# A change to a kernel

A Trainium2 kernel in raw Bass. Each change is traced through the code before it is run; then its result is given, and at the end why.

## The inputs

The reference program's inputs, by name, type and shape:

~~~text
x: float32 [4, 512, 512]
fside_BxSxS_0: float32 [4, 512, 512]
cond_512: float32 [4, 128]
L0_cond_w: float32 [512]
L0_cond_u: float32 [512]
L0_attn_Wq: float32 [512, 512]
L0_attn_Wk: float32 [512, 512]
L0_attn_Wv: float32 [512, 512]
L0_attn_Wg: float32 [512, 512]
L0_attn_Wo: float32 [512, 512]
L0_attn_gamma: float32 [512]
L0_attn_beta: float32 [512]
L0_cond2_w: float32 [512]
L0_cond2_u: float32 [512]
L0_ffn_gate_weight: float32 [16, 512]
L0_ffn_e_score_correction_bias: float32 [16]
L0_ffn_gate_proj: float32 [16, 352, 512]
L0_ffn_up_proj: float32 [16, 352, 512]
L0_ffn_down_proj: float32 [16, 512, 352]
L0_ffn_shared_gate_w: float32 [704, 512]
L0_ffn_shared_up_w: float32 [704, 512]
L0_ffn_shared_down_w: float32 [512, 704]
L1_cond_w: float32 [512]
L1_cond_u: float32 [512]
L1_attn_W_in: float32 [2192, 512]
L1_attn_W_theta: float32 [32, 512]
L1_attn_W_lambda: float32 [16, 512]
L1_attn_W_out: float32 [512, 1024]
L1_attn_B_bias: float32 [1, 64]
L1_attn_C_bias: float32 [1, 64]
L1_attn_A_log: float32 [16]
L1_attn_D_param: float32 [16]
L1_attn_dt_bias: float32 [16]
L1_cond2_w: float32 [512]
L1_cond2_u: float32 [512]
L1_ffn_gate_w: float32 [2048, 512]
L1_ffn_up_w: float32 [2048, 512]
L1_ffn_down_w: float32 [512, 2048]
~~~

## The kernel

This version passes the check below. Parts that the changes do not touch are left out, as marked.

~~~python
from contextlib import ExitStack
import concourse.bass as bass
from concourse import mybir
import numpy as np
F32 = mybir.dt.float32
F32R = mybir.dt.float32r
BF16 = mybir.dt.bfloat16
U32 = mybir.dt.uint32
ALU = mybir.AluOpType
ACT = mybir.ActivationFunctionType
AX = mybir.AxisListType
P = 128
NB, T, D = 4, 512, 512
NC = D // P
NT = T // P
# ... lines 16 to 21 stand in the diff
GUW, DW = 2 * NC * P, D
TOPK = 6
SLOTS = 256
NTL = (NB * T * TOPK + NE * (SLOTS - 1)) // SLOTS
CAP = NB * T
# ... lines 27 to 37 left out
    def __init__(self, sem, per, unit=1, before=0):
        self.sem, self.per, self.unit, self.before = sem, per, unit, before
    def at(self, b, k):
        return (b * self.per + k + self.before) * self.unit
def constant_table():
    parts = {}
    eye = np.eye(P)
    parts["ident"] = eye
    parts["ones"] = np.ones((P, P))
    parts["avg_d"] = np.full((P, P), 1.0 / D)
    parts["shift"] = np.eye(P, k=1)
# ... lines 49 to 58 stand in the diff
        rope[m, m + SN // 2] = 1.0
    parts["rope"] = rope
    parts["avg_n"] = np.full((P, SN), 1.0 / SN)
    parts["avg_h"] = np.full((P, SN), 1.0 / SH)
    parts["tri"] = np.triu(np.ones((P, P)))
    parts["low16"] = np.tile(np.tril(np.ones((NE, NE)), -1).reshape(1, -1), (P, 1))
    parts["low4"] = np.tile(np.tril(np.ones((4, 4)), -1).reshape(1, -1), (P, 1))
    expert = np.arange(NE)
    parts["ebase"] = np.tile(expert * CAP - 1.0, (P, 1))
    parts["eidx"] = np.tile(expert, (P, 1))
    parts["cidx"] = np.tile(np.arange(TOPK), (P, 1))
    parts["jidx"] = np.tile(np.arange(NTL), (P, 1))
    parts["tokid"] = np.arange(NB * NT) * P + np.arange(P)[:, None]
    parts["eps"] = np.tile(np.array([[1e-5, 1.1920929e-07, 1.0, 0.0]]), (P, 1))
    at, n = {}, 0
    for k, v in parts.items():
        at[k] = (n, v.shape[1])
        n += v.shape[1]
    return at, np.concatenate(list(parts.values()), 1).astype(np.float32)
def value_selectors():
    selv = np.zeros((P, GK, HPC, GK), np.float32)
    for h in range(HPC):
        for v in range(GK):
            selv[h * GK + v, v, h, :] = 1.0
    return selv.reshape(P, -1)
def expert_rows():
    sel = np.zeros((3, NE, NE * EI), np.float32)
    for e in range(NE):
        sel[:, e, e * EI:(e + 1) * EI] = 1.0
    return sel.reshape(3 * NE, -1)
# ... lines 89 to 94 stand in the diff
    d_gu = nc.dram_tensor("scratch_gu", [NE, P, 2 * NC, EI], F32, kind="Internal").ap()
    d_ids = nc.dram_tensor("scratch_ids", [NE * CAP, 1], U, kind="Internal").ap()
    d_y = nc.dram_tensor("scratch_y", [NTL * SLOTS, D], F32, kind="Internal").ap()
    ctx = ExitStack()
    with ctx:
        def sb(name, cols, parts=P):
            return ctx.enter_context(nc.sbuf_tensor("sb_" + name, [parts, cols], F32))
        def ev(name, per, unit=1, before=0):
            return Event(ctx.enter_context(nc.semaphore(name)), per, unit, before)
        def series(name, steps, once=False):
            sem = ctx.enter_context(nc.semaphore(name))
            return [Event(sem, 0 if once else steps, 1, i) for i in range(steps)]
        banks = [ctx.enter_context(nc.psum_tensor(f"bank{i}", [P, 512], F32)) for i in range(8)]
        def bank(i, rows=P):
            return banks[i][0:rows, :]
        passed = ctx.enter_context(nc.semaphore("passed"))
        def hold(eng):
            eng.sem_inc(passed, 1)
        const = sb("const", ctab.shape[1])
        def cst(name, rows=P):
            a, n = cat[name]
            return const[0:rows, a:a + n]
        eps_ln, eps_rms, one = (const[:, cat["eps"][0] + i:cat["eps"][0] + i + 1] for i in range(3))
        xT = sb("xT", NC * T)
        hT = sb("hT", NC * T)
# ... lines 120 to 122 left out
        def carve(n, parts=P):
            pos[0] += n
            return small[0:parts, pos[0] - n:pos[0]]
        wu = carve(LAYERS * 2 * NC)
# ... lines 127 to 133 left out
        gb = carve(2 * NC)
        gate_bias = carve(NE)
        comb = carve(NT * NE)
        gwT = carve(NC * NE)
# ... lines 138 to 153 left out
        NTK = NT * TOPK
# ... lines 155 to 159 left out
        tile_tab = comb.bitcast(U), gwT.bitcast(U)
        WCOLS = 17408
        work = sb("work", WCOLS)
        def w(a, n, parts=P):
            assert a + n <= WCOLS, (a, n)
            return work[0:parts, a:a + n]
# ... lines 166 to 176 stand in the diff
        setup_pe, wo_beta = series("setup_pe", 2, once=True)
        setup_act, wo_scaled = series("setup_act", 2, once=True)
# ... lines 179 to 198 left out
        prep_a = ev("prep_a", 0)
        prep_q = ev("prep_q", 0)
# ... lines 201 to 217 stand in the diff
        h1_ready, m_mask, m_slot = series("row_dve", 3)
        ln_cent = ev("ln_cent", NC)
# ... lines 220 to 298 left out
        def ch(ap, c):
            return ap[:, c * T:(c + 1) * T]
        def r3(ap, n):
            return ap.rearrange("p (a n) -> p a n", n=n)
# ... lines 303 to 324 stand in the diff
        zeros = inter[1][:, 0:NE * CAP // P]
        ekp, eup = (R[2][:, i * 1024:(i + 1) * 1024] for i in range(2))
        nf2, nb2 = (R[3][:, i * 1024:(i + 1) * 1024] for i in range(2))
        fmin_e, fmin_u = small2[:, 4 * T:5 * T], w(16896, T)
        fch = [big[:, 11264 + s * T:11264 + (s + 1) * T] for s in range(2)]
        egu = [w(a, 2 * NC * EC * P).rearrange("p (a o) -> p a o", o=EC * P) for a in (10240, 0, 3584)]
        edn = [w(a, EC * D) for a in (13312, 6656, 8192)]
        hg = [r3(big[:, a:a + 2 * D], D) for a in (768, 9408)]
        yo = [w(14848 + s * 1024, 1024) for s in range(2)]
        xt = [r3(xT[:, s * 1024:(s + 1) * 1024], SLOTS) for s in range(2)]
        einter = [hT[:, s * 768:(s + 1) * 768] for s in range(2)]
        esg = big[:, 0:768]
        NIN, NQV = 4, 3
# ... lines 338 to 406 left out
        block = ctx.enter_context(nc.Block())
# ... lines 408 to 419 stand in the diff
                    sp.wait_ge(r_done.sem, r_done.at(m - 2, 1))
                sp.dma_start(fch[m % 2], A["fT"][b][c]).then_inc(ld_f[m % 2].sem, 16)
            def lay_out(e):
                n = 0
                while n < EI:
                    t, at = divmod(ST * P + e * EI + n, P)
                    k = min(P - at, EI - n)
                    src = A["moe_w"][t][:, 0:GUW].rearrange("p (a o) -> p a o", o=P)[:, :, at:at + k]
                    sp.dma_start(d_gu[e][:, :, n:n + k], src).then_inc(relaid.sem, 16)
                    n += k
            pieces = sum((ST * P + (e + 1) * EI - 1) // P - (ST * P + e * EI) // P + 1 for e in range(NE))
# ... lines 431 to 441 stand in the diff
                b, _, c = pair_of(m)
                sp.wait_ge(r_done.sem, r_done.at(m, 1))
                for g in range(2):
                    sp.dma_start(d_r[b, g][:, c, :], ch(R[g], c)).then_inc(st_r[m % 2].sem, 16)
            def load_prep(i):
                if i >= NIN:
                    sp.wait_ge(prep_q.sem, i - NIN + 1)
                sp.dma_start(pin[i % NIN], A["w_fq"][i] if i < NFQ else A["w_mx"][i - NFQ])\
                  .then_inc(prep_ld[i % NIN].sem, 16)
            def store_prep(i):
                s = i % 2
                sp.wait_ge(prep_c.sem, i + 1)
                if i < NFQ:
                    dst = scratch_fq[i // 4][:, :, (i % 4) * P:(i % 4 + 1) * P]
                else:
                    k = i - NFQ
                    dst = scratch_mx[k // 12][(k // 4) % 3][:, :, (k % 4) * P:(k % 4 + 1) * P]
                sp.dma_start(dst, r3(pt_[s], P)).then_inc(prep_st[s].sem, 16)
# ... lines 460 to 488 left out
            for b in range(NB):
                if b + 1 < NB:
                    if b:
                        sp.wait_ge(st_x1.sem, st_x1.at(b - 1, 1))
                    sp.dma_start(r3(X1[(b + 1) % 2], T), A["xT"][b + 1]).then_inc(ld_x.sem, 16)
                m0 = NC * (b + 1)
# ... lines 495 to 503 stand in the diff
                    sp.dma_start(d_h[b * T + t * P:b * T + (t + 1) * P, :], hrow[t % 2])\
# ... lines 505 to 551 left out
            for b in range(NB):
# ... lines 553 to 564 left out
                for ib in range(FB):
# ... lines 566 to 568 left out
                    elif ib == 1:
# ... lines 570 to 577 left out
            sp.dma_start(out[NB - 1], r3(X2[(NB - 1) % 2][:, :], T)).then_inc(stored.sem, 16)
# ... lines 579 to 641 stand in the diff
                for k in range(NC):
                    pe.wait_ge(ln_cent.sem, ln_cent.at(b, k + 1))
                    for oc in range(NC):
                        mm = pe.matmul(bank(OB[oc]), wo[:, k, oc * P:(oc + 1) * P], ch(yT, k),
# ... lines 646 to 648 left out
                    if k == 0:
                        for q in range(NC):
                            pe.wait_ge(ln_sq.sem, ln_sq.at(b, q + 1))
                            mm = pe.matmul(bank(6), cst("avg_d"), ch(ysq, q), start=(q == 0), stop=(q == NC - 1))
                        mm.then_inc(ln_var.sem, 1)
            def route_and_share(b):
# ... lines 655 to 675 left out
                for j in range(ST):
                    for which, event, free in ((0, m_gate, m_silu), (1, m_up, m_prod)):
                        if j:
                            pe.wait_ge(free.sem, free.at(b, j))
                        for k in range(NC):
                            a = (which * NC + k) * P
                            mm = pe.matmul(bank(4 + which), shw[j][:, a:a + P], ch(h1, k),
                                           start=(k == 0), stop=(k == NC - 1))
                        mm.then_inc(event.sem, 1)
                    if j == 1:
                        pe.wait_ge(m_mask.sem, m_mask.at(b, 1))
                        pe.matmul(bank(7)[:, 64:128], cst("tri"), rk[:, 448:512], start=True, stop=True)
                        pe.matmul(bank(7)[:, 128:192], cst("ones"), rk[:, 448:512], start=True, stop=True)\
                          .then_inc(m_pref.sem, 1)
# ... lines 690 to 706 stand in the diff
                for c in range(NC):
# ... lines 708 to 711 left out
            def expert_x(j):
                pe.wait_ge(e_rows[j % 2].sem, 32 * (j // 2 + 1))
                for s in range(2):
                    if j:
                        pe.wait_ge(e_xt.sem, e_xt.at(j - 1, s + 1))
                    for c in range(NC):
                        mm = pe.transpose(bank(XB[s])[:, c * P:(c + 1) * P], hg[j % 2][:, s, c * P:(c + 1) * P], idn)
# ... lines 719 to 776 left out
            for b in range(NB):
# ... lines 778 to 788 left out
                for i in range(NT * 4):
                    k, m = i // 4, (2, 3, 0, 1)[i % 4]
                    if i == 2:
# ... lines 792 to 797 left out
                        pe.matmul(bank(5, SN), cst("avg_h", SH), dtt, start=True, stop=True).then_inc(s_dtavg.sem, 1)
# ... lines 799 to 973 left out
        def ratio_exps(act, m, second):
# ... lines 975 to 977 left out
            else:
                act.wait_ge(r_min.sem, r_min.at(m, 1))
                act.activation(ekp[:, T:2 * T], fmin_e, ACT.Exp)
                act.activation(eup[:, T:2 * T], fmin_u, ACT.Exp).then_inc(r_exp.sem, 1)
        @block.scalar
        def _(act):
# ... lines 984 to 990 stand in the diff
            act.activation(dec0, dec0, ACT.Exp, scale=-1.0).then_inc(setup_act.sem, 1)
# ... lines 992 to 998 stand in the diff
                for n in steps:
                    if n % 3 == 0:
# ... lines 1001 to 1033 stand in the diff
                act.wait_ge(ln_var.sem, ln_var.at(b, 1))
                act.activation(sdv, bank(6), ACT.Sqrt, bias=eps_ln).then_inc(ln_sd.sem, 1)
                for c in range(NC):
                    act.wait_ge(x1a.sem, x1a.at(b, c + 1))
                    act.activation(ch(h1, c), ch(X1[b % 2], c), ACT.Sigmoid).then_inc(sig1.sem, 1)
                act.wait_ge(m_logit.sem, m_logit.at(b, 1))
                act.activation(comb, bank(7)[:, 0:NT * NE], ACT.Sigmoid).then_inc(m_score.sem, 1)
                for t in range(NT):
# ... lines 1042 to 1044 left out
                    act.activation(hrow[t % 2], bank(4 + t % 2), ACT.Copy).then_inc(m_hrow.sem, 1)
# ... lines 1046 to 1074 left out
            def expert_y(j):
                for s in range(2):
# ... lines 1077 to 1081 left out
                    act.activation(yo[j % 2][:, s * D:(s + 1) * D], bank(s), ACT.Copy).then_inc(e_y.sem, 1)
            expert_xt(0)
            for j in range(NTL):
# ... lines 1085 to 1097 left out
                for i in prep_tiles(j - 1):
# ... lines 1099 to 1101 left out
                    act.activation(pt_[i % 2], bank(7), ACT.Copy).then_inc(prep_c.sem, 1)
# ... lines 1103 to 1105 left out
            def sigmoid2(b, k):
                act.wait_ge(x2_ready.sem, x2_ready.at(b, k + 1))
                act.activation(tile_of(hT, k), tile_of(X2[b % 2], k), ACT.Sigmoid).then_inc(sig2.sem, 1)
            for k in range(NT):
                sigmoid2(0, k)
            for b in range(NB):
                act.wait_ge(s_proj.sem, s_proj.at(b, 1))
                act.activation(vt, bank(2)[64:64 + SH, :], ACT.Copy).then_inc(s_raw.sem, 1)
# ... lines 1114 to 1117 left out
                act.activation(lamt, bank(2)[96:96 + SH, :], ACT.Sigmoid).then_inc(s_th.sem, 1)
# ... lines 1119 to 1148 left out
                def normalise(k):
                    act.wait_ge(s_yr.sem, s_yr.at(b, k + 1))
                    act.activation(Yt[k % 2], Yt[k % 2], ACT.Copy, scale=ss[:, 2:3]).then_inc(s_yn.sem, 1)
# ... lines 1152 to 1156 left out
                for k in range(NT):
# ... lines 1158 to 1168 left out
                    act.activation(ss[:, 1:2], ss[:, 0:1], ACT.Sqrt, bias=eps_rms, scale=1.0 / DI).then_inc(s_yss.sem, 1)
                normalise(NT - 1)
                y_evacuate(NT - 1)
                for k in range(NT):
                    act.wait_ge(x3_ready.sem, x3_ready.at(b, k + 1))
                    act.activation(tile_of(hT, k), tile_of(X2[b % 2], k), ACT.Sigmoid).then_inc(sig3.sem, 1)
                for i in range(FB * NT + 1):
                    if b + 1 < NB and i >= 8 and i % 2 == 0 and i < 16:
                        sigmoid2(b + 1, (i - 8) // 2)
                    if i < NT:
                        act.wait_ge(f_tq.sem, f_tq.at(b, i + 1))
                        act.activation(xqT[:, :, i * P:(i + 1) * P], r3(bank(6), P), ACT.Copy).then_inc(f_xT.sem, 1)
# ... lines 1181 to 1185 left out
                    if i:
# ... lines 1187 to 1189 left out
                            act.wait_ge(f_down.sem, f_down.at(b, ib - 1))
                        act.activation(hqT[ib % 2][:, :, t * P:(t + 1) * P], r3(bank(6), P), ACT.Copy)\
# ... lines 1192 to 1210 stand in the diff
                for i in range(NTK):
                    tk = b * NT + i // TOPK
# ... lines 1213 to 1216 left out
            for j in range(NTL):
# ... lines 1218 to 1220 left out
                elif j:
# ... lines 1222 to 1269 left out
        def _(dve):
            tt, ts, stt = dve.tensor_tensor, dve.tensor_scalar, dve.scalar_tensor_tensor
            def bcast(ap, n):
                return ap.unsqueeze(2).to_broadcast([ap.shape[0], ap.shape[1], n])
# ... lines 1274 to 1311 left out
            def ratio_step(r):
# ... lines 1313 to 1316 left out
                if step % 3 == 0:
                    done = r_exp if step == 0 else r_exp2
                    dve.wait_ge(done.sem, done.at(m, 1))
# ... lines 1320 to 1323 left out
                    for a in range(2):
                        src = ekp[:, a * T:(a + 1) * T]
# ... lines 1326 to 1352 left out
            def gate0(b):
                for c in range(NC):
                    dve.wait_ge(sig0.sem, sig0.at(b, c + 1))
                    q = tt(ch(hT, c), ch(hT, c), ch(R[0], c), ALU.mult)
                q.then_inc(h0_ready.sem, 1)
            ratio_start(0)
            for r in range(24):
                if r == 21:
# ... lines 1361 to 1382 stand in the diff
                dve.wait_ge(ln_sd.sem, ln_sd.at(b, 1))
# ... lines 1384 to 1386 left out
                for oc in range(NC):
                    dve.wait_ge(o_done.sem, o_done.at(b, oc + 1))
                    tt(ch(ysq, oc), bank(OB[oc]), sdv, ALU.mult)
                    dve.drain()
                    stt(out=ch(x, oc), in0=ch(ysq, oc), scalar=wob[:, oc:oc + 1], in1=ch(x, oc),
# ... lines 1392 to 1397 left out
            def route(b):
                sc = comb
                sfc, pr, grp, gcm, grk = rk[:, 64:128], rk[:, 128:224], rk[:, 224:240], rk[:, 240:304], rk[:, 304:320]
                gcm2, rnk, wsum, mask = rk[:, 320:384], rk[:, 384:448], rk[:, 512:520], rk[:, 448:512]
# ... lines 1402 to 1412 left out
                def ranks(val, n, c1, c2, low, rank):
                    v3 = r3(val, n)
                    others = v3.unsqueeze(2).to_broadcast([P, NT, n, n])
                    own = v3.unsqueeze(3).to_broadcast([P, NT, n, n])
# ... lines 1417 to 1433 left out
                ts(mask, rnk, TOPK - 0.5, None, ALU.is_lt).then_inc(m_mask.sem, 1)
# ... lines 1435 to 1457 left out
            def place(b):
# ... lines 1459 to 1469 left out
                dst = sel_slot[:, b * NTK:(b + 1) * NTK]
# ... lines 1471 to 1474 left out
                dve.tensor_copy(slot_u[b % 2], dst).then_inc(m_slot.sem, 1)
                dve.drain()
            def tile_tables():
# ... lines 1478 to 1505 left out
                NALL = NB * NTK
                dims = [P, NALL, NE]
                own, off, phys = rk[:, 1024:1024 + NALL * NE], rk[:, 512:512 + NALL], rk[:, 640:640 + NALL]
# ... lines 1509 to 1520 left out
            def pads(i):
                dve.memset(egu[i][:, :, EI:EC * P], 0.0)
                dve.memset(edn[i][:, 2 * D:3 * D], 0.0).then_inc(e_pad[i].sem, 1)
            for b in range(NB):
# ... lines 1525 to 1547 left out
                for oc in range(NC):
                    tt(ch(x, oc), ch(x, oc), bank(oc), ALU.add).then_inc(x1b.sem, 1)
# ... lines 1550 to 1557 left out
            def block_scales(i):
                dve.wait_ge(prep_ld[i % NIN].sem, 16 * (i // NIN + 1))
                src, amx = pin[i % NIN], pamx[i % NQV]
# ... lines 1561 to 1574 left out
            def round_blocks(i):
                v, m, amx = pv[i % NQV], pm[i % NQV], pamx[i % NQV]
                dve.wait_ge(prep_a.sem, i + 1)
                if i < NFQ:
# ... lines 1579 to 1582 left out
                    stt(out=r3(pq[i % 2], P), in0=r3(v, P), scalar=MAGIC, in1=bcast(amx[:, 4:8], P),
                        op0=ALU.subtract, op1=ALU.mult).then_inc(prep_q.sem, 1)
                else:
# ... lines 1586 to 1592 left out
                    tt(r3(pq[i % 2], QB), r3(v, QB), bcast(amx[:, 16:32], QB), ALU.mult).then_inc(prep_q.sem, 1)
# ... lines 1594 to 1610 left out
            def weigh(b, k):
# ... lines 1612 to 1623 left out
                dve.sem_inc(y_sum.sem, 1)
# ... lines 1625 to 1629 left out
            def gate2(b, k):
# ... lines 1631 to 1633 left out
                tt(tile_of(hT, k), tile_of(hT, k), tile_of(R[2], k), ALU.mult).then_inc(h2_ready.sem, 1)
# ... lines 1635 to 1641 left out
            for b in range(NB):
# ... lines 1643 to 1645 left out
                stt(out=nab, in0=vt, scalar=-1.0, in1=vt, op0=ALU.mult, op1=ALU.min).then_inc(s_v.sem, 1)
# ... lines 1647 to 1708 left out
                tt(r3(dend, SH), r3(csl, SH), tm[:, :, 2, :], ALU.subtract).then_inc(s_tmc.sem, 1)
# ... lines 1710 to 1717 left out
                for k in range(NT):
                    def differences(g):
# ... lines 1720 to 1722 left out
                        tt(r3(Md[:, g % 2, :], P), r3(bank(5 + g % 2), P),
                           bcast(tm[:, k, 2, g * 4:(g + 1) * 4], P), ALU.subtract).then_inc(s_diff.sem, 1)
# ... lines 1725 to 1775 left out
                for k in range(NT):
# ... lines 1777 to 1781 left out
                    tt(tile_of(hT, k), tile_of(hT, k), tile_of(R[3], k), ALU.mult).then_inc(h_tile.sem, 1)
# ... lines 1783 to 1811 left out
                for oc in range(NC):
                    x = ch(X2[b % 2], oc)
                    tt(x, x, bank(oc), ALU.add).then_inc(x4_ready.sem, 1)
# ... lines 1815 to 1860 left out
def kernel(**inputs):
# ... lines 1862 to 1865 left out
    A = {k: nc.dram_tensor(k, list(v.shape), F32, kind="ExternalInput").ap() for k, v in arrays.items()}
# ... lines 1867 to 1872 left out
~~~

## The check

Each version is built for the chip and then run in the instruction-level simulator with its race detector on. The run must end, and the outputs must be finite and agree with the reference within bounds. A version can fail by a data race, a semaphore race, a deadlock, NaN or inf, wrong values, a read of memory that it has not written, or a refusal by the build. The simulator fills memory that was never written with NaN and refuses most reads of bytes that still belong to an earlier tile.

## Change 1, to the kernel above

~~~diff
--- before.py
+++ after.py
@@ -16,6 +16,7 @@
 LAYERS = 4
 GH, GK = 16, 32
 HPC = P // GK
+NL, NLM = 7, 4
 NE, EI, NSH = 16, 352, 2
 ST = -(-NSH * EI // P)
 MT = ST + NE * EI // P
@@ -49,10 +50,12 @@
     edge = np.zeros((P, P))
     edge[P - 1, 0] = 1.0
     parts["edge"] = edge
-    red = np.zeros((P, 15, HPC))
-    for h in range(HPC):
-        red[h * GK:(h + 1) * GK, 7, h] = 1.0
-    parts["red"] = red.reshape(P, -1)
+    head = np.arange(P) // GK
+    parts["own_head"] = (head[:, None] == head).astype(np.float32)
+    for i in range(NLM):
+        row, at, size = np.arange(P), np.arange(P // 2), 1 << i
+        parts[f"pairs{i}"] = ((row[:, None] // (2 * size) == at // size) &
+                              (row[:, None] % (2 * size) < size)).astype(np.float32)
     rope = np.zeros((P, SN))
     for m in range(SN // 2):
         rope[m + SN // 2, m] = -1.0
@@ -89,6 +92,8 @@
 def build(nc, A, out, scratch_fq, scratch_mx):
     cat, ctab = constant_table()
     U = mybir.dt.uint32
+    d_wo = nc.dram_tensor("scratch_wo", [P, NC * D], F32, kind="Internal").ap()
+    d_gb = nc.dram_tensor("scratch_gb", [P, 2 * NC], F32, kind="Internal").ap()
     d_x = nc.dram_tensor("scratch_x", [NB, P, NC, T], F32, kind="Internal").ap()
     d_h = nc.dram_tensor("scratch_h", [NB * T, D], F32, kind="Internal").ap()
     d_r = nc.dram_tensor("scratch_r", [NB, 2, P, NC, T], F32, kind="Internal").ap()
@@ -166,11 +171,10 @@
         RCOLS = 12288
         parts = sb("parts", RCOLS)
         big = parts[:, :]
-        vparts = ctx.enter_context(nc.sbuf_tensor("sb_vparts", [P, 4 * T], F32R))
-        selv_r = ctx.enter_context(nc.sbuf_tensor("sb_selv_r", [P, GK * P], F32R))
+        gla = sb("gla", 5632)
         small2 = sb("small2", 2 * T + 3 * T)
         ld_const = ev("ld_const", 0, 16)
-        ld_selv = ev("ld_selv", 0, 16)
+        by_head = ev("by_head", 0, 16)
         ld_shared = ev("ld_shared", 0, 16)
         ld_x = ev("ld_x", 1, 16)
         st_x1 = ev("st_x1", 1, 16)
@@ -201,17 +205,24 @@
         prep_t = ev("prep_t", 0)
         prep_c = ev("prep_c", 0)
         prep_st = [ev(f"prep_st{i}", 0, 16) for i in range(2)]
-        ld_gw = ev("ld_gw", NC, 16)
-        g_proj = ev("g_proj", NC)
-        g_evac = ev("g_evac", NC)
-        g_vlo = ev("g_vlo", NC)
-        NS = NC * GK
-        g_bc = ev("g_bc", NS)
-        g_scan = ev("g_scan", NS)
-        g_prod = ev("g_prod", NS, 1, 1)
-        NG = GK // 4
-        g_red = ev("g_red", NC * NG)
-        y_evac = ev("y_evac", NC, 1, 1)
+        NU = NB * NC
+        ld_gw = ev("ld_gw", 4, 16)
+        g_proj = ev("g_proj", 4)
+        g_evac = ev("g_evac", 4)
+        g_pool = ev("g_pool", 2)
+        g_qe = ev("g_qe", 1)
+        g_s = ev("g_s", NL)
+        g_upd = ev("g_upd", NL)
+        g_mrg = ev("g_mrg", NLM)
+        g_rect = ev("g_rect", NL - NLM)
+        g_kt = ev("g_kt", 1)
+        g_ktm = ev("g_ktm", 1)
+        g_kv = ev("g_kv", 1)
+        g_sbd = ev("g_sbd", 1)
+        g_d = ev("g_d", 1)
+        g_dv = ev("g_dv", 1)
+        g_y = ev("g_y", 1)
+        y_evac = ev("y_evac", 1)
         ld_wo = ev("ld_wo", 0, 16)
         ln_mean, ln_var, m_logit, m_pref = series("row_pe", 4)
         ln_sd, m_score = series("row_act", 2)
@@ -303,22 +314,28 @@
         def tile_of(x, k):
             return x[:, 0:NC * T].rearrange("p (c t) -> p c t", c=NC)[:, :, k * P:(k + 1) * P]
         gw = w(0, 4 * NC * P).rearrange("p (m c o) -> p m c o", m=4, c=NC)
-        qg, kg, ag = [[w(a + i * T, T) for a in (2048, 10240)] for i in range(3)]
-        NSB, NPB = 3, 6
+        qS, kS, aS = [[w(a + i * T, T) for i in range(2)] for a in (2048, 3072, 4096)]
+        qa, tots = w(5120, T), w(5632, T)
+        tot, at = [], 0
+        for i in range(1, NL + 1):
+            tot.append(tots[:, at:at + (T >> i)])
+            at += T >> i
+        qe = [gla[:, i * 2048:(i + 1) * 2048] for i in range(2)]
+        qk, dv, qc = gla[:, 4096:4608], gla[:, 4608:5120], gla[:, 5120:5504]
+        Am = [w(6144, 2048), big[:, 0:2048]]
+        Vt = [w(10240 + i * T, T) for i in range(2)]
+        ktm, Sbd = w(11264, 3 * P), w(11648, 3 * P)
+        PIECES = (3, 1, 0, 2)
         OB = (1, 2, 3, 7)
-        Sb = [w(3584 + s * T, T) for s in range(NSB)]
-        Pb = [w(5120 + s * T, T) for s in range(NPB)]
         yT = w(8192, NC * T)
         h1 = yT
         ysq = w(10240, NC * T)
         sdv = w(12288, T)
         wo = w(12800, NC * D).rearrange("p (c o) -> p c o", c=NC)
-        PB0, PB = (6, 5, 4, 7), (0, 1, 2, 3)
-        vhi, vlo = [[vparts[:, (2 * s + i) * T:(2 * s + i + 1) * T] for s in range(2)] for i in range(2)]
+        PB0 = (6, 5, 4, 7)
         X1 = [xT[:, :], w(14848, NC * T)]
         rk = w(3584, 3 * 1024)
         hrow = [w(6656 + s * 512, 512) for s in range(2)]
-        selv_raw = w(3584, GK * P)
         shw = [big[:, 2048 + j * (GUW + DW):2048 + (j + 1) * (GUW + DW)] for j in range(ST)]
         sgt = [small2[:, s * T:(s + 1) * T] for s in range(2)]
         inter = [small2[:, (2 + s) * T:(3 + s) * T] for s in range(2)]
@@ -408,12 +425,19 @@
         @block.sync
         def _(sp):
             for dst, src in ((const[:, :], A["consts"]), (condT, A["condT"]),
-                             (wu, A["wu"]), (gb, A["gb"]), (gwT, A["gwT"]),
+                             (wu, A["wu"]), (gwT, A["gwT"]),
                              (gate_bias, A["gate_bias"].rearrange("(a n) -> a n", a=1).to_broadcast([P, NE])),
                              (bcb, A["bc_bias"]), (alog, A["A_log"].rearrange("(a n) -> a n", n=1)),
                              (dtb, A["dt_bias"].rearrange("(a n) -> a n", n=1)),
                              (Dbc, A["D_param"].rearrange("(a n) -> a n", a=1).to_broadcast([P, SH]))):
                 sp.dma_start(dst, src).then_inc(ld_const.sem, 16)
+            for h in range(HPC):
+                for dst, src in ((d_wo, A["wo"].rearrange("p c o -> p (c o)")), (d_gb, A["gb"])):
+                    sp.dma_start(dst[h * GK:(h + 1) * GK].rearrange("(g j) n -> g j n", j=4),
+                                 src.rearrange("(j g h) n -> h g j n", j=4, h=HPC)[h]).then_inc(by_head.sem, 16)
+            def load_piece(c, i):
+                m = PIECES[i]
+                sp.dma_start(gw[:, m, :, :], A["w_qkvg"][c][:, m, :, :]).then_inc(ld_gw.sem, 16)
             def load_f(m):
                 b, _, c = pair_of(m)
                 if m >= 2:
@@ -431,11 +455,13 @@
             load_f(0)
             load_f(1)
             sp.dma_start(r3(X1[0], T), A["xT"][0]).then_inc(ld_x.sem, 16)
-            sp.dma_start(gw, A["w_qkvg"][0]).then_inc(ld_gw.sem, 16)
-            sp.dma_start(selv_raw, A["selv"]).then_inc(ld_selv.sem, 16)
-            sp.dma_start(wo, A["wo"]).then_inc(ld_wo.sem, 16)
+            for i in range(4):
+                load_piece(0, i)
             for j in range(ST):
                 sp.dma_start(shw[j], A["moe_w"][j]).then_inc(ld_shared.sem, 16)
+            sp.wait_ge(by_head.sem, 16 * 2 * HPC)
+            sp.dma_start(wo, d_wo.rearrange("p (c o) -> p c o", c=NC)).then_inc(ld_wo.sem, 16)
+            sp.dma_start(gb, d_gb).then_inc(ld_wo.sem, 16)
             load_f(2)
             load_f(3)
             def store_r(m):
@@ -495,9 +521,11 @@
                 load_f(m0)
                 load_f(m0 + 1)
                 for c in range(1, NC + 1):
-                    sp.wait_ge(g_proj.sem, g_proj.at(b, c))
-                    if b * NC + c < NB * NC:
-                        sp.dma_start(gw, A["w_qkvg"][c % NC]).then_inc(ld_gw.sem, 16)
+                    u = b * NC + c
+                    for i in range(4):
+                        sp.wait_ge(g_proj.sem, g_proj.at(u - 1, i + 1))
+                        if u < NU:
+                            load_piece(c % NC, i)
                     lay_out(b * NC + c - 1)
                 for t in range(NT):
                     sp.wait_ge(m_hrow.sem, m_hrow.at(b, t + 1))
@@ -579,63 +607,121 @@
             sp.wait_ge(stored.sem, 16 * NB)
         @block.tensor
         def _(pe):
-            pe.wait_ge(ld_const.sem, 16 * 10)
+            pe.wait_ge(ld_const.sem, 16 * 9)
             idn = cst("ident")
             pe.matmul(bank(0)[:, 0:NB], cst("ones"), condT, start=True, stop=True).then_inc(setup_pe.sem, 1)
-            def project(banks_of, m, k):
-                return pe.matmul(bank(banks_of[m]), gw[:, m, k, :], ch(hT, k), start=(k == 0), stop=(k == NC - 1))
+            def project(u, i):
+                c, m = u % NC, PIECES[i]
+                if c and i == 0:
+                    pe.wait_ge(ld_gw.sem, ld_gw.at(u, 4))
+                if c and i >= 2:
+                    pe.wait_ge(g_evac.sem, g_evac.at(u, i - 1))
+                elif c > 1:
+                    pe.wait_ge(g_evac.sem, g_evac.at(u - 1, i + 3))
+                dst = bank(i % 2 if c else PB0[m])
+                for n in range(NT if m == 2 else 1):
+                    for k in range(NC):
+                        if m == 2:
+                            mm = pe.matmul(dst[:, n * P:(n + 1) * P], ch(hT, k)[:, n * P:(n + 1) * P], gw[:, m, k, :],
+                                           start=(k == 0), stop=(k == NC - 1))
+                        else:
+                            mm = pe.matmul(dst, gw[:, m, k, :], ch(hT, k), start=(k == 0), stop=(k == NC - 1))
+                mm.then_inc(g_proj.sem, 1)
+            def scores(u, i):
+                if i:
+                    pe.wait_ge(g_upd.sem, g_upd.at(u, i))
+                else:
+                    pe.wait_ge(g_qe.sem, g_qe.at(u, 1))
+                if i >= 2:
+                    done, k = (g_mrg, i - 1) if i - 2 < NLM else (g_rect, i - 1 - NLM)
+                    pe.wait_ge(done.sem, done.at(u, k))
+                elif u % NC == 0:
+                    pe.wait_ge(g_evac.sem, g_evac.at(u, 4))
+                else:
+                    pe.wait_ge(g_rect.sem, g_rect.at(u - 1, i + 2))
+                size, first = 1 << i, 2 + (u * NL + i) % 2 * 2
+                late = qe[u % 2].rearrange("p (h k n a l) -> p h k n a l", h=HPC, k=NT, a=2, l=size)
+                for k in range(NT):
+                    dst = bank(first + k // 2)[:, k % 2 * 256:k % 2 * 256 + 256]
+                    mm = pe.matmul(dst.rearrange("p (h n l) -> p h n l", h=HPC, l=size), kS[u % 2][:, k * P:(k + 1) * P],
+                                   late[:, :, k, :, 1, :], start=True, stop=True)
+                mm.then_inc(g_s.sem, 1)
+            def key_transposes(u):
+                pe.wait_ge(g_upd.sem, g_upd.at(u, NL))
+                pe.wait_ge(g_dv.sem, g_dv.at(u, 1))
+                for k in range(NT - 1):
+                    mm = pe.transpose(bank(7)[:, k * P:(k + 1) * P], kS[u % 2][:, k * P:(k + 1) * P], idn)
+                mm.then_inc(g_kt.sem, 1)
+            def states(u):
+                pe.wait_ge(g_ktm.sem, g_ktm.at(u, 1))
+                for k in range(NT - 1):
+                    mm = pe.matmul(bank(7)[:, k * P:(k + 1) * P], ktm[:, k * P:(k + 1) * P],
+                                   Vt[u % 2][:, k * P:(k + 1) * P], start=True, stop=True)
+                mm.then_inc(g_kv.sem, 1)
+            def same_step(u):
+                pe.wait_ge(g_pool.sem, g_pool.at(u, 2))
+                if u % NC:
+                    pe.wait_ge(g_sbd.sem, g_sbd.at(u - 1, 1))
+                for k in range(NT):
+                    mm = pe.matmul(bank(7)[:, 384 + k * HPC:384 + (k + 1) * HPC], qk[:, k * P:(k + 1) * P],
+                                   cst("own_head")[:, ::GK], start=True, stop=True)
+                mm.then_inc(g_d.sem, 1)
+            def values(u, blocks):
+                if 0 in blocks:
+                    pe.wait_ge(g_rect.sem, g_rect.at(u, NL - NLM))
+                    pe.wait_ge(g_mrg.sem, g_mrg.at(u, NLM))
+                    if u:
+                        pe.wait_ge(y_evac.sem, y_evac.at(u - 1, 1))
+                for k in blocks:
+                    for h in range(HPC):
+                        a = k * P + h * GK
+                        pe.matmul(bank(6)[h * GK:(h + 1) * GK, k * P:(k + 1) * P], Vt[u % 2][:, a:a + GK],
+                                  Am[u % 2][:, (k * HPC + h) * P:(k * HPC + h + 1) * P], start=(k == 0), stop=False)
+            def values_end(u):
+                for k in range(NT):
+                    pe.matmul(bank(6)[:, k * P:(k + 1) * P], dv[:, k * P:(k + 1) * P], idn, start=False, stop=False)
+                pe.wait_ge(g_sbd.sem, g_sbd.at(u, 1))
+                for k in range(NT - 1):
+                    mm = pe.matmul(bank(6)[:, (k + 1) * P:(k + 2) * P], Sbd[:, k * P:(k + 1) * P],
+                                   qc[:, k * P:(k + 1) * P], start=False, stop=(k == NT - 2))
+                mm.then_inc(g_y.sem, 1)
             def chunk(b, c):
                 u = b * NC + c
-                pe.wait_ge(g_evac.sem, u + 1)
-                pe.wait_ge(g_vlo.sem, u + 1)
-                hold(pe)
-                if c < NC - 1:
-                    pe.wait_ge(ld_gw.sem, (u + 2) * 16)
-                    hold(pe)
-                for v in range(GK):
-                    if v >= 3:
-                        pe.wait_ge(g_scan.sem, u * GK + v - 2)
-                    elif c:
-                        pe.wait_ge(g_scan.sem, u * GK)
-                    selv = selv_r[:, v * P:(v + 1) * P]
-                    pe.matmul(bank(5 + v % 3), selv, vhi[c % 2], start=True, stop=False)
-                    pe.matmul(bank(5 + v % 3), selv, vlo[c % 2], start=False, stop=True).then_inc(g_bc.sem, 1)
-                    if c < NC - 1 and v % 3 < 2 and v < 24:
-                        n = v // 3 * 2 + v % 3
-                        mm = project(PB, n // NC, n % NC)
-                        if n == 4 * NC - 1:
-                            mm.then_inc(g_proj.sem, 1)
-                    if v >= 6 and v % 4 == 2:
-                        reduce_group(b, c, v // 4 - 1)
-                    if c and v == 2:
-                        reduce_group(b, c - 1, NG - 1)
-                    if c == NC - 1 and v in (8, 10, 12):
-                        k = (v - 8) // 2
-                        pe.matmul(bank(0), cst("avg_d"), ch(yT, k), start=(k == 0), stop=False)
-                    if b == 0 and c == NC - 1 and v in (16, 18, 20, 22):
-                        if v == 16:
-                            pe.wait_ge(ld_wo.sem, 16)
-                        oc = (v - 16) // 2
+                for i in range(NL):
+                    scores(u, i)
+                    if i == 0 and c:
+                        key_transposes(u - 1)
+                    if i == 1 and c:
+                        states(u - 1)
+                    if i < 3 and c < NC - 1:
+                        project(u + 1, i)
+                    if i == 3:
+                        same_step(u)
+                    if i in (3, 4) and c:
+                        values(u - 1, range(2 * i - 6, 2 * i - 4))
+                    if i == 4 and c:
+                        values_end(u - 1)
+                    if i == 5 and c < NC - 1:
+                        project(u + 1, 3)
+                    if b == 0 and c == NC - 1 and i < NC:
+                        if i == 0:
+                            pe.wait_ge(ld_wo.sem, 32)
+                            pe.wait_ge(g_evac.sem, g_evac.at(u, 4))
                         for k in range(NC):
-                            mm = pe.matmul(bank(1)[:, oc:oc + 1], wo[:, k, oc * P:(oc + 1) * P],
+                            mm = pe.matmul(bank(1)[:, i:i + 1], wo[:, k, i * P:(i + 1) * P],
                                            gb[:, NC + k:NC + k + 1], start=(k == 0), stop=(k == NC - 1))
-                        if v == 22:
+                        if i == NC - 1:
                             mm.then_inc(wo_beta.sem, 1)
                 if c == NC - 1:
-                    reduce_group(b, c, NG - 1)
-            def reduce_group(b, c, g):
-                u = b * NC + c
-                pe.wait_ge(g_prod.sem, u * GK + 4 * g + 5)
-                if g == 0:
-                    pe.wait_ge(y_evac.sem, u + 1)
-                    hold(pe)
-                red = cst("red")[:, (7 - g) * HPC:(15 - g) * HPC]
-                for j in range(4):
-                    mm = pe.matmul(bank(4)[32 * j:32 * j + 32, :], red, Pb[(c * GK + 4 * g + j) % NPB],
-                                   start=(g == 0), stop=(g == NG - 1))
-                mm.then_inc(g_red.sem, 1)
+                    pe.wait_ge(y_evac.sem, y_evac.at(u - 1, 1))
+                    for k in range(NC - 1):
+                        pe.matmul(bank(0), cst("avg_d"), ch(yT, k), start=(k == 0), stop=False)
+                    key_transposes(u)
+                    values(u, range(NT))
+                    states(u)
+                    values_end(u)
             def attention_out(b):
-                pe.wait_ge(y_evac.sem, y_evac.at(b, NC))
+                pe.wait_ge(y_evac.sem, y_evac.at(b * NC + NC - 1, 1))
                 pe.matmul(bank(0), cst("avg_d"), ch(yT, NC - 1), start=False, stop=True).then_inc(ln_mean.sem, 1)
                 if b == 0:
                     pe.wait_ge(wo_scaled.sem, wo_scaled.at(0, 1))
@@ -690,17 +776,14 @@
                     if j:
                         shared_down(j - 1)
                 shared_down(ST - 1)
-            pe.wait_ge(ld_gw.sem, 16)
             for b in range(NB):
                 pe.wait_ge(h0_ready.sem, b + 1)
+                pe.wait_ge(ld_gw.sem, ld_gw.at(b * NC, 4))
                 if b:
-                    pe.wait_ge(ld_gw.sem, ld_gw.at(b, 1))
                     pe.wait_ge(m_slot.sem, m_slot.at(b - 1, 1))
                     pe.wait_ge(m_prod.sem, m_prod.at(b - 1, ST))
-                for m in range(4):
-                    for k in range(NC):
-                        mm = project(PB0, m, k)
-                mm.then_inc(g_proj.sem, 1)
+                for i in range(4):
+                    project(b * NC, i)
                 if b:
                     pe.wait_ge(x1b.sem, x1b.at(b - 1, NC))
                     hold(pe)
@@ -984,7 +1067,7 @@
             act.sem_inc(y_evac.sem, 1)
             act.wait_ge(setup_pe.sem, setup_pe.at(0, 1))
             act.activation(tf, bank(0)[:, 0:NB], ACT.Sigmoid)
-            act.wait_ge(ld_const.sem, 16 * 10)
+            act.wait_ge(ld_const.sem, 16 * 9)
             act.activation(dec0.rearrange("p (l c) -> p l c", l=LAYERS), wu4[:, :, 0, :], ACT.Exp)
             act.activation(negA, alog, ACT.Exp)
             act.drain()
@@ -992,7 +1075,7 @@
             def sigmoids0(b):
                 act.wait_ge(ld_x.sem, 16 * (b + 1))
                 if b:
-                    act.wait_ge(g_proj.sem, g_proj.at(b - 1, NC))
+                    act.wait_ge(g_proj.sem, g_proj.at(b * NC - 1, 4))
                 for c in range(NC):
                     act.activation(ch(hT, c), ch(X1[b % 2], c), ACT.Sigmoid).then_inc(sig0.sem, 1)
             def exps(m, steps):
@@ -1001,33 +1084,77 @@
                         ratio_exps(act, m + n // 6, n % 6 == 3)
             exps(0, range(6))
             sigmoids0(0)
-            act.wait_ge(ld_selv.sem, 16)
-            for h in range(2):
-                act.activation(selv_r[:, h * 2048:(h + 1) * 2048], selv_raw[:, h * 2048:(h + 1) * 2048], ACT.Copy)
             exps(0, range(6, 24))
-            def evacuate(b, c):
-                s = c % 2
-                act.wait_ge(g_proj.sem, g_proj.at(b, c + 1))
-                if c >= 2:
-                    act.wait_ge(g_prod.sem, g_prod.at(b, (c - 1) * GK))
-                q, k, v, g = PB if c else PB0
-                act.activation(vhi[s], bank(v), ACT.Copy)
-                act.activation(ag[s], bank(g), ACT.Sigmoid)
-                act.activation(kg[s], bank(k), ACT.Copy)
-                act.activation(qg[s], bank(q), ACT.Copy, scale=float(GK) ** -0.5).then_inc(g_evac.sem, 1)
+            def evacuate(u, i):
+                c, m = u % NC, PIECES[i]
+                act.wait_ge(g_proj.sem, g_proj.at(u, i + 1))
+                if m == 0 and u >= 2:
+                    act.wait_ge(g_pool.sem, g_pool.at(u - 2, 2))
+                src = bank(i % 2 if c else PB0[m])
+                dst = (qS, kS, Vt, aS)[m][u % 2]
+                if m == 3:
+                    q = act.activation(dst, src, ACT.Sigmoid)
+                elif m == 0:
+                    q = act.activation(dst, src, ACT.Copy, scale=float(GK) ** -0.5)
+                else:
+                    q = act.activation(dst, src, ACT.Copy)
+                q.then_inc(g_evac.sem, 1)
+            def spread(u):
+                act.wait_ge(g_pool.sem, g_pool.at(u, 1))
+                for h in range(HPC):
+                    r = slice(h * GK, (h + 1) * GK)
+                    q = act.activation(qe[u % 2][r, h * T:(h + 1) * T], qa[r, :], ACT.Copy)
+                q.then_inc(g_qe.sem, 1)
+            def rectangles(u, i):
+                act.wait_ge(g_s.sem, g_s.at(u, i + 1))
+                if i == NLM:
+                    act.wait_ge(g_mrg.sem, g_mrg.at(u, NLM))
+                size, first = 1 << i, 2 + (u * NL + i) % 2 * 2
+                dst = Am[u % 2].rearrange("p (g n a l) -> p g n a l", g=16, a=2, l=size)
+                for half in range(2):
+                    src = bank(first + half).rearrange("p (g n l) -> p g n l", g=8, l=size)
+                    for n in range(P // 2 // size):
+                        r = slice(2 * size * n, 2 * size * n + size)
+                        q = act.activation(dst[r, 8 * half:8 * half + 8, n, 1, :], src[r, :, n, :], ACT.Copy)
+                q.then_inc(g_rect.sem, 1)
+            def carry_over(u):
+                act.wait_ge(g_upd.sem, g_upd.at(u, NL))
+                for h in range(HPC):
+                    r = slice(h * GK, (h + 1) * GK)
+                    act.activation(qc[r, :], qe[u % 2][r, h * T + P:(h + 1) * T], ACT.Copy)
+                act.wait_ge(g_kt.sem, g_kt.at(u, 1))
+                act.activation(ktm, bank(7)[:, 0:3 * P], ACT.Copy).then_inc(g_ktm.sem, 1)
+            def y_out(u):
+                act.wait_ge(g_y.sem, g_y.at(u, 1))
+                act.activation(ch(yT, u % NC), bank(6), ACT.Copy).then_inc(y_evac.sem, 1)
             for b in range(NB):
-                evacuate(b, 0)
+                for i in range(4):
+                    evacuate(b * NC, i)
+                spread(b * NC)
                 for c in range(NC):
+                    u = b * NC + c
+                    if c:
+                        carry_over(u - 1)
                     if c + 1 < NC:
-                        evacuate(b, c + 1)
+                        for i in range(3):
+                            evacuate(u + 1, i)
                     elif b == 0:
                         act.wait_ge(wo_beta.sem, wo_beta.at(0, 1))
                         act.activation(wob, bank(1)[:, 0:NC], ACT.Copy)
                         for k in range(NC):
                             q = act.activation(wo[:, k, :], wo[:, k, :], ACT.Copy, scale=gb[:, k:k + 1])
                         q.then_inc(wo_scaled.sem, 1)
-                    act.wait_ge(g_red.sem, g_red.at(b, (c + 1) * NG))
-                    act.activation(ch(yT, c), bank(4), ACT.Copy).then_inc(y_evac.sem, 1)
+                    rectangles(u, 4)
+                    if c:
+                        y_out(u - 1)
+                    if c + 1 < NC:
+                        spread(u + 1)
+                    rectangles(u, 5)
+                    if c + 1 < NC:
+                        evacuate(u + 1, 3)
+                    rectangles(u, 6)
+                carry_over(b * NC + NC - 1)
+                y_out(b * NC + NC - 1)
                 for c in range(NC):
                     act.wait_ge(ln_cent.sem, ln_cent.at(b, c + 1))
                     act.activation(ch(ysq, c), ch(yT, c), ACT.Square).then_inc(ln_sq.sem, 1)
@@ -1192,19 +1319,25 @@
                            .then_inc(f_hT.sem, 1)
         @block.gpsimd
         def _(pool):
-            pool.sem_inc(g_prod.sem, 1)
             pool.memset(zeros, 0.0)
+            for x in (qe[0], qe[1], Am[1]):
+                pool.memset(x, 0.0)
             pool.drain()
             pool.dma_start(d_ids.rearrange("(p n) o -> p (n o)", p=P), zeros.bitcast(U)).then_inc(ids_zero.sem, 16)
             for b in range(NB):
                 if b:
                     pool.wait_ge(st_h[0].sem, st_h[0].at(b - 1, 2))
                     pool.wait_ge(st_h[1].sem, st_h[1].at(b - 1, 2))
-                for i in range(NS):
-                    pool.wait_ge(g_scan.sem, g_scan.at(b, i + 1))
-                    if i >= NPB:
-                        pool.wait_ge(g_red.sem, g_red.at(b, (i - NPB) // 4 + 1))
-                    pool.tensor_tensor(Pb[i % NPB], Sb[i % NSB], qg[i // GK % 2], ALU.mult).then_inc(g_prod.sem, 1)
+                pool.memset(Am[0], 0.0)
+                pool.drain()
+                for u in range(b * NC, (b + 1) * NC):
+                    pool.wait_ge(g_evac.sem, g_evac.at(u, 3))
+                    if u:
+                        pool.wait_ge(g_qe.sem, g_qe.at(u - 1, 1))
+                    pool.tensor_tensor(qa, qS[u % 2], aS[u % 2], ALU.mult).then_inc(g_pool.sem, 1)
+                    if u:
+                        pool.wait_ge(g_d.sem, g_d.at(u - 1, 1))
+                    pool.tensor_tensor(qk, qS[u % 2], kS[u % 2], ALU.mult).then_inc(g_pool.sem, 1)
                 if b == 0:
                     pool.wait_ge(ids_zero.sem, 16)
                 pool.wait_ge(m_slot.sem, m_slot.at(b, 1))
@@ -1361,22 +1494,56 @@
                     gate0(0)
                 ratio_step(r)
             def attention(b):
-                def v_low(c):
-                    dve.wait_ge(g_evac.sem, g_evac.at(b, c + 1))
-                    tt(vlo[c % 2], bank((PB if c else PB0)[2]), vhi[c % 2].bitcast(F32), ALU.subtract)\
-                        .then_inc(g_vlo.sem, 1)
-                v_low(0)
-                for i in range(NS):
-                    c, s = i // GK, i % NSB
-                    if i % GK == GK - 2 and c + 1 < NC:
-                        v_low(c + 1)
-                    if i >= NSB:
-                        dve.wait_ge(g_prod.sem, g_prod.at(b, i - NSB + 1))
-                    dve.wait_ge(g_bc.sem, g_bc.at(b, i + 1))
-                    kv = bank(5 + i % GK % 3)
-                    tt(kv, kv, kg[c % 2], ALU.mult)
-                    dve.drain()
-                    dve.tensor_tensor_scan(Sb[s], ag[c % 2], kv, 0.0, ALU.mult, ALU.add).then_inc(g_scan.sem, 1)
+                def level(u, i):
+                    size = 1 << i
+                    now = tot[i - 1] if i else aS[u % 2]
+                    now2 = r3(now, 2)
+                    n = T // 2 // size
+                    dve.wait_ge(g_s.sem, g_s.at(u, i + 1))
+                    if i == 0:
+                        dve.wait_ge(g_pool.sem, g_pool.at(u, 2))
+                    late = qe[u % 2].rearrange("p (h n a l) -> p h n a l", h=HPC, a=2, l=size)[:, :, :, 1, :]
+                    tt(late, late, now2[:, :, 0].unsqueeze(1).unsqueeze(3).to_broadcast([P, HPC, n, size]), ALU.mult)
+                    early = kS[u % 2].rearrange("p (n a l) -> p n a l", a=2, l=size)[:, :, 0, :]
+                    tt(early, early, bcast(now2[:, :, 1], size), ALU.mult).then_inc(g_upd.sem, 1)
+                    tt(tot[i], now2[:, :, 0], now2[:, :, 1], ALU.mult)
+                    if i < NLM:
+                        if i == 0 and u >= 2:
+                            dve.wait_ge(g_y.sem, g_y.at(u - 2, 1))
+                        first = 2 + (u * NL + i) % 2 * 2
+                        dst = Am[u % 2].rearrange("p (g n a l) -> p g n a l", g=16, a=2, l=size)
+                        mask = cst(f"pairs{i}").bitcast(U32).rearrange("p (n l) -> p n l", l=size).unsqueeze(1)\
+                            .to_broadcast([P, 8, P // 2 // size, size])
+                        for half in range(2):
+                            q = dve.copy_predicated(dst[:, 8 * half:8 * half + 8, :, 1, :], mask,
+                                                    bank(first + half).rearrange("p (g n l) -> p g n l", g=8, l=size))
+                        q.then_inc(g_mrg.sem, 1)
+                    dve.drain()
+                def block_states(u):
+                    dve.wait_ge(g_kv.sem, g_kv.at(u, 1))
+                    own = cst("own_head").unsqueeze(1).to_broadcast([P, NT - 1, P])
+                    q = tt(r3(Sbd, P), r3(bank(7)[:, 0:3 * P], P), own, ALU.mult)
+                    for k in range(1, NT - 1):
+                        dve.drain()
+                        a, e = Sbd[:, (k - 1) * P:k * P], Sbd[:, k * P:(k + 1) * P]
+                        q = stt(out=e, in0=a, scalar=tot[NL - 1][:, k:k + 1], in1=e, op0=ALU.mult, op1=ALU.add)
+                    q.then_inc(g_sbd.sem, 1)
+                    dve.drain()
+                def same_step(u):
+                    dve.wait_ge(g_d.sem, g_d.at(u, 1))
+                    dve.wait_ge(g_evac.sem, g_evac.at(u, 4))
+                    if u:
+                        dve.wait_ge(g_y.sem, g_y.at(u - 1, 1))
+                    tt(r3(dv, GK), r3(Vt[u % 2], GK), bcast(bank(7)[:, 384:400], GK), ALU.mult).then_inc(g_dv.sem, 1)
+                for c in range(NC):
+                    u = b * NC + c
+                    for i in range(NL):
+                        level(u, i)
+                        if i == 2 and c:
+                            block_states(u - 1)
+                        if i == 5:
+                            same_step(u)
+                block_states(b * NC + NC - 1)
                 dve.wait_ge(ln_mean.sem, ln_mean.at(b, 1))
                 for c in range(NC):
                     tt(ch(yT, c), ch(yT, c), bank(0), ALU.subtract).then_inc(ln_cent.sem, 1)
~~~

### Trace

1. The diff, hunk by hunk.
- Constants: `NL, NLM = 7, 4`; table `red` (60 columns) becomes `own_head` (128) and `pairs0..3` (4×64).
- DRAM: new `d_wo`, `d_gb`.
- SBUF: `vparts` and `selv_r` give way to `gla` (5632 columns); `by_head` replaces `ld_selv`.
- Events: the new `g_*` set; `ld_gw` and `g_proj` get per 4; `y_evac` goes from `ev("y_evac", NC, 1, 1)` to `ev("y_evac", 1)`.
- Views: `qS,kS,aS,qa,tots,qe,qk,dv,qc,Am,Vt,ktm,Sbd`.
- SP: 9 constant loads, regrouped `wo`/`gb`, per-piece `gw` loads.
- PE: `project`, `scores`, `key_transposes`, `states`, `same_step`, `values`, `values_end`, `chunk`, `attention_out`.
- ACT: `evacuate`, `spread`, `rectangles`, `carry_over`, `y_out`.
- Pool: memsets and two products per unit; its initial `sem_inc` of `g_prod` goes.
- DVE: `level`, `block_states`, `same_step`.

2. Space. Removed: 2048+4096 = 6144 columns. Added: 5632, plus 384−60 = 324 in `const`, making 5956. SBUF shrinks. `tots` needs 256+128+64+32+16+8+4 = 508 of 512 columns.

3. Constant loads. The list is const, condT, wu, gwT, gate_bias, bcb, alog, dtb, Dbc, which is nine. PE and ACT both wait for `16 * 9`. `gb` now arrives under `ld_wo`, and `pe.wait_ge(ld_wo.sem, 32)` covers both loads. `by_head` gets 4·2 DMAs, and `16 * 2 * HPC` = 128 is the full count. Closed.

4. Can piece loads share `ld_gw` safely? For u=1, piece i is issued after `g_proj.at(0, i+1)`, and PE reached unit 0 only after `ld_gw.at(0,4)` = 64. Readers wait for 128, the total of everything issued, so a partial increment cannot satisfy it early. Closed.

5. PSUM for the scores. Unit 0 level 0 uses banks 2,3; level 1 uses 4,5; level 2 uses 2,3 again after `g_mrg.at(0,1)`. Level 6 waits for `g_rect.at(u,1)`, which is rectangle 4 on the same pair. Unit 1 level 0 has first=4, last used by level 5 of unit 0, and waits for `g_rect.at(0,2)`. This is consistent. Projection banks 0,1 are freed by `g_evac` waits.

6. Flags in bank 6. `values` sets start only for k=0, once in each quadrant h. The Trainium skill's PSUM page says that clears the whole bank for the quadrant written, so blocks k=1..3 overwrite first, and `dv` and `Sbd` then add. Four quadrants are handled separately. Correct.

7. Operand legality. Rectangle slices start at 0/32/64/96 (size 16), 0/64 (size 32) and 0 (size 64). Pool operands `qa,qS,aS,qk,kS` are all SBUF. The `copy_predicated` mask is a U32 view of 1.0/0.0. `late` has three free dimensions. No fault is visible here.

8. Does the new order cycle? Middle unit u=1: PE level 0 needs `g_qe(1)`; ACT issued `spread(1)` during unit 0. ACT `carry_over(0)` needs `g_kt(0)`, issued after PE scores(1,0). `evacuate(2,0..2)` needs PE projections at levels 0..2. `y_out(0)` needs `values_end(0)` at level 4, which needs `g_sbd(0)`, issued by DVE after level(1,2). DVE `same_step(1)` wants `g_y(0)`, also from level 4. `evacuate(2,3)` follows PE level 5. No cycle.

9. Reuse of the two-deep buffers. `kS[0]` for unit 2 is written after `g_proj.at(2,2)`, which PE issues at level 1 of chunk 1, after `key_transposes(0)`. `Vt[0]` is rewritten after projection 3 at level 5, behind `values_end(0)`. `qS` waits for `g_pool.at(u-2,2)`. `Am` waits for `g_y.at(u-2,1)`. `Am[0]` shares columns with `hrow`; the memset follows both `st_h` waits. Closed.

10. `y_evac` numbering. The definition is now `ev("y_evac", 1)`, so `before` = 0 and `at(u,1)` = u+1. Is the counter zero before the first `y_out`? The ACT block still contains, as unchanged context just above the edited wait, `act.sem_inc(y_evac.sem, 1)`. The old event had before=1 to account for it. Pool's matching initial increment was removed with `g_prod`, but this one was not. After `y_out(u)` the counter is therefore u+2, and every wait `at(u,1)` passes after `y_out(u-1)`.

11. Consequence in `values(u)`. At u=1 the wait is `at(0,1)` = 1, met at once by the initial increment. Is bank 6 still protected from PE writing while ACT reads it? `values(1,...)` first waits for `g_rect.at(1,3)`, incremented by `rectangles(1, 6)`, which ACT issues after `y_out(0)`. The Trainium skill describes ScalarE's queue as strict FIFO, so this place is at least indirectly held.

12. At the end of chunk 3 of b=0, `pe.wait_ge(y_evac.sem, y_evac.at(u - 1, 1))` with u=3 wants 3. The counter is 3 after initial + `y_out(0)` + `y_out(1)`. PE then reads `ch(yT, k)` for k=0..2, but `ch(yT,2)` is written by `y_out(2)`. Does another wait cover it? The last `g_rect` wait in `scores(3,6)` is `g_rect.at(3,1)`, rectangle 4, which ACT issues before `y_out(2)`. `scores(3,6)` also waits for `g_upd.at(3,6)`, DVE level 5; DVE's own waits reach PE's `g_s`, and `g_s(3,6)` rests on `g_mrg`. None follows `y_out(2)`. The write and the read are unordered.

13. `attention_out(0)` is more direct. It waits for `y_evac.at(3,1)` = 4. The counter is 4 after initial, `y_out(0)`, `y_out(1)`, `y_out(2)`. PE has just issued `values_end(3)`, whose `g_y` increment is what releases `y_out(3)`. The very next matmul, `ch(yT, NC - 1)` into bank 0, reads columns that `y_out(3)` is about to write. The preceding `values(3)` wait reaches only rectangle 6 of unit 3, ahead of `y_out(3)` in ACT's queue. Nothing orders them, in every block b.

14. Could the same excess show first as NaN or wrong values? The stale read would feed the mean, but the two accesses to `yT` are themselves unordered with the race detector on, and step 12's pair comes earlier than any output.

15. Weighing: steps 2 to 9 close. The certain fault is the leftover initial increment against an event now counted from zero. The first unordered pair is ACT's write of `ch(yT,2)` against PE's averaging matmul, then `ch(yT,3)` in `attention_out`. The forecast is a data race on SBUF; a read of unwritten or NaN data is the less likely first report.

Verdict before the run: it fails with a data race (chance of passing: 3 in 100).

### Result

The version failed with a data race.

~~~text
RaceCondition: Single-core race (core 0)
READ(sb_work) without proper synchronization with prior op WRITE(sb_work) which is Activation instruction #125, but this READ is only synchronized with Activation instructions through #124.
Prior Instruction I-13914 : ACT Activation wait:S[g_y]>=3 out=[dt.float32@sb_work_set+9216:[[17408, 128], [1, 512]]] in=[dt.float32@bank6_set:[[512, 128], [1, 512]], 0, 1, 0] func=ActivationFunctionType.Copy  update:S[y_evac]++1
Current Instruction I-4529 :  PE Matmult out=[dt.float32@bank0_set:[[512, 128], [1, 512]]] in=[dt.float32@sb_work_set+9216:[[17408, 128], [1, 512]], dt.float32@sb_const_set+256:[[1737, 128], [1, 128]]] start_tensor_calc=False stop_tensor_calc=False tile_size=(128, 128) tile_position=(0, 0) 
~~~

## Trying a fix

Step 12 found this pair: I-13914 (waits `g_y` >= 3) is `y_out(2)`, and 9216 = 8192 + 2·512 is `ch(yT, 2)`; I-4529 is the `avg_d` matmul. A repair must remove step 10's leftover `act.sem_inc(y_evac.sem, 1)`, which cures step 13 too.

~~~diff
--- before.py
+++ after.py
@@ -1065,5 +1065,4 @@
         @block.scalar
         def _(act):
-            act.sem_inc(y_evac.sem, 1)
             act.wait_ge(setup_pe.sem, setup_pe.at(0, 1))
             act.activation(tf, bank(0)[:, 0:NB], ACT.Sigmoid)
~~~

`y_evac` then reads u+1 only after `y_out(u)`, so all three printed waits cover the writes they name. The stricter waits should not deadlock: `y_out(2)` needs only `values_end(2)`, issued at level 4 of unit 3, and `y_out(3)` needs `values_end(3)`, issued before `attention_out`. The remaining risk is a second fault later in the block, hidden so far, or a left-out line that counts on the old increment. Chance of passing: 86 in 100.

The patched version passed the check.

The run confirms that dropping the increment cures the fault: the three printed `y_evac` waits now count completed copies, and the later order shows no second fault; the patched version was not run on a chip. The patch adds no wait and gives up no part of the change; PE only loses a start that came too early. The forecast's risk of a hidden fault did not come true. The try's word "must" was too strong: keeping the increment and defining the event with `before` = 1 again, as `ev("y_evac", 1, 1, 1)`, would make the same waits count correctly.

## Why change 1 failed

The rule that decides is a count in the code: `at` must give the count that `y_evac` reaches only with the copy it names, start-up increments included. Before the change both halves belonged together: `before` = 1 matched the start-up increment, which let the first `reduce_group` pass its raw wait for `u + 1`, and that same wait at c=3 covered the copy into `ch(yT, 2)`. Now `if u:` skips the first wait.

A chip could be harmed too (not run). The Trainium skill's architecture page says engines run in parallel and only semaphores order them. PE could average old `yT` bytes.

The trace in hindsight. The forecast was right. Steps 10 and 12 decided it and hold: the leftover increment, then exactly the pair reported. The second place, step 13, stands in the failing code but is not in the message; the patched version lacks it, because the wait for 4 then needs `y_out(3)`. The pass in the simulator also settles for the checker the doubts of steps 2 to 9 (space, operand legality, cycles, buffer reuse), though not for the chip. The finding rested on no left-out lines.

To carry over. When a change alters an event's `before` offset or the start-up `sem_inc` on its semaphore, look for the other half, also in unchanged lines, and recount what each `at(...)` wait then proves complete.
